# A change to a kernel

A Trainium2 kernel in raw Bass. Each change is traced through the code before it is run; then its result is given, and at the end why.

## The inputs

From the reference program:

~~~python
kernel_name = 'mk_hybrid_d2_jaxref_r8_0ae5a7'
~~~

The reference program's inputs, by name, type and shape:

~~~text
L0_attn_a_x: float32 [1, 2048, 128]
L0_attn_a_W_in: float32 [512, 128]
L0_attn_a_conv_w: float32 [256, 1, 4]
L0_attn_a_conv_b: float32 [256]
L0_attn_a_W_B: float32 [64, 256]
L0_attn_a_W_C: float32 [256, 64]
L0_attn_a_D_param: float32 [256]
L0_attn_a_W_out: float32 [128, 256]
L0_attn_a_ln_gamma: float32 [128]
L0_attn_a_ln_beta: float32 [128]
L0_attn_b_Wq: float32 [128, 128]
L0_attn_b_bq: float32 [128]
L0_attn_b_Wk: float32 [128, 128]
L0_attn_b_bk: float32 [128]
L0_attn_b_Wv: float32 [128, 128]
L0_attn_b_bv: float32 [128]
L0_attn_b_Wo: float32 [128, 128]
L0_attn_b_bo: float32 [128]
L0_attn_b_W1: float32 [128, 512]
L0_attn_b_b1: float32 [512]
L0_attn_b_W2: float32 [512, 128]
L0_attn_b_b2: float32 [128]
L0_attn_b_ln1_w: float32 [128]
L0_attn_b_ln1_b: float32 [128]
L0_attn_b_ln2_w: float32 [128]
L0_attn_b_ln2_b: float32 [128]
L0_ffn_Wr: float32 [128, 9]
L0_ffn_Wg: float32 [9, 128, 352]
L0_ffn_Wu: float32 [9, 128, 352]
L0_ffn_Wd: float32 [9, 352, 128]
L1_attn_a_Wq: float32 [128, 128]
L1_attn_a_Wk: float32 [128, 128]
L1_attn_a_Wv: float32 [128, 128]
L1_attn_a_Wo: float32 [128, 128]
L1_attn_b_bind_key: float32 [128]
L1_attn_b_unbind_key: float32 [128]
L1_attn_b_gate: float32 [1]
L1_attn_b_decay: float32 []
L1_ffn_norm1_w: float32 [128]
L1_ffn_norm2_w: float32 [128]
L1_ffn_wq: float32 [128, 128]
L1_ffn_wk: float32 [128, 128]
L1_ffn_wv: float32 [128, 128]
L1_ffn_wo: float32 [128, 128]
L1_ffn_router_w: float32 [128, 8]
L1_ffn_sh_gate: float32 [128, 256]
L1_ffn_sh_up: float32 [128, 256]
L1_ffn_sh_down: float32 [256, 128]
L1_ffn_e_gate: float32 [8, 128, 256]
L1_ffn_e_up: float32 [8, 128, 256]
L1_ffn_e_down: float32 [8, 256, 128]
~~~

## The kernel

This version passes the check below. Parts that the changes do not touch are left out, as marked.

~~~python
import concourse.bass as bass
from concourse import mybir
from contextlib import ExitStack
from functools import partial
fp32 = mybir.dt.float32
bf16 = mybir.dt.bfloat16
fp32r = mybir.dt.float32r
u32 = mybir.dt.uint32
ALU = mybir.AluOpType
ACT = mybir.ActivationFunctionType
AX = mybir.AxisListType
P = 128
N_TOK = 2048
D = 128
TILES = N_TOK // P
CHUNK = 512
CHUNKS = N_TOK // CHUNK
TPC = CHUNK // P
# ... lines 19 to 39 left out
    def after(self, n):
        return self.sem, self.at + n
    def passed(self, n):
        self.at = self.at + n
class Core:
# ... lines 45 to 49 left out
    def sbuf(self, name, shape, dt=fp32):
        return self.ctx.enter_context(self.nc.sbuf_tensor(name, shape, dt))
    def layer(self, buffers):
        held = ExitStack()
        self.layers = self.layers + 1
        made = {name: held.enter_context(self.nc.sbuf_tensor(f"{name}_{self.layers}", shape, dt))
                for name, shape, dt in buffers}
# ... lines 57 to 61 left out
class Chain:
    def __init__(self, engine, steps):
        self.engine = engine
# ... lines 65 to 70 left out
    def link(self, ins):
        self.mark(ins)
        self.engine.wait_ge(*self.steps.after(self.offset + self.n))
def along(row):
    return row.rearrange("p (o d) -> p o d", o=1).broadcast_to((P, TILES, D))
def bank(c, n, width=CHUNK):
    return c.ps[:, n * CHUNK:n * CHUNK + width]
# ... lines 78 to 115 left out
    def step(ins):
        ins.then_inc(built.sem, 1)
        n_built[0] += 1
        pool.wait_ge(*built.after(n_built[0]))
    def keep(view, width, base, coef, step_, fill):
        step(pool.affine_select(out=view, in_=view, compare_op=ALU.is_ge, fill=fill, base=base,
                                pattern=[[step_, width]], channel_multiplier=coef))
    step(pool.tensor_copy(c.ident16[:], c.ident[:]))
    step(pool.memset(c.flip[:], 0.0))
    for total in (0, D):
        step(pool.affine_select(out=c.flip[:], in_=c.flip[:], compare_op=ALU.not_equal, fill=1.0,
                                base=-total, pattern=[[1, P]], channel_multiplier=1))
    step(pool.iota(c.expert_ids_i[:], pattern=[[1, 16]], base=0, channel_multiplier=0))
    step(pool.tensor_copy(c.expert_ids[:], c.expert_ids_i[:]))
    for n, back in enumerate(WINDOWS):
        for first in (False, True):
            m = c.mask_q[:, n, 1 if first else 0, :]
            step(pool.memset(m, 0.0))
            keep(m, 2 * P, P, 1, -1, MASKED)
            keep(m, 2 * P, back - P, -1, 1, MASKED)
            if first:
                keep(m, 2 * P, -P, 0, 1, MASKED)
        m = c.mask_k[:, n, :]
        step(pool.memset(m, 0.0))
        keep(m, 2 * P, 0, -1, 1, MASKED)
        keep(m, 2 * P, back, 1, -1, MASKED)
    return n_built[0]
def load_later_constants(c, sp):
    n_loaded = 0
    loaded = c.count("const_later_loaded")
    def load(dst, src):
        sp.dma_start(dst, src).then_inc(loaded.sem, 16)
    columns = [(name, dst) for name, dst in c.columns.items() if not name.startswith("L0_attn_a")]
    for name, dst in columns:
        for n in range(dst.shape[1]):
            load(dst[:, n:n + 1], c.i[name][n * P:(n + 1) * P].rearrange("(p o) -> p o", o=1))
            n_loaded += 1
    for name, dst in c.rows.items():
        if not name.startswith("L0_attn_a"):
            load(dst, c.i[name].partition_broadcast(P))
            n_loaded += 1
    load(c.w1[:], c.i["L0_attn_b_W1"])
    load(c.w2[:], c.i["L0_attn_b_W2"].rearrange("(n p) d -> p n d", p=P))
    load(c.router0[:], c.i["L0_ffn_Wr"])
    load(c.router1[:], c.i["L1_ffn_router_w"])
    n_loaded += 4
    for n, name in enumerate(c.proj_names):
        load(c.proj[:, n, :], c.i[name])
        n_loaded += 1
    for s, name in enumerate(("bind", "unbind")):
        key = c.i[f"L1_attn_b_{name}_key"].rearrange("(o n) -> o n", o=1)
        for half in range(2):
            load(c.keys_twice[s:s + 1, half * D:(half + 1) * D], key)
            n_loaded += 1
    sp.wait_ge(*loaded.after(16 * n_loaded))
    return n_loaded
def later_constants_stage(c):
    n_loaded = [0]
    n_built = [0]
    with c.nc.Block() as block:
        @block.sync
        def _(sp):
            n_loaded[0] = load_later_constants(c, sp)
        @block.gpsimd
        def _(pool):
            n_built[0] = build_later_constants(c, pool)
    c.count("const_later_loaded").passed(16 * n_loaded[0])
    c.count("const_later_built").passed(n_built[0])
def norm_stage(c, src, dst, rms=False, transpose=False, scale=None, shift=None, first=False, router=None, onto=None,
               experts=None):
    nc = c.nc
    eps = RMS_EPS if rms else LN_EPS
    chain_s = c.count("dve_chain")
    stats_ready = c.count("norm_stats_ready")
    rstd_ready = c.count("norm_rstd_ready")
    tile_ready = c.count("norm_tile_ready")
    bank_ready = c.count("norm_bank_ready")
    bank_taken = c.count("norm_bank_taken")
    links = [0]
    logits_ready = c.count("router_logits_ready")
# ... lines 196 to 201 stand in the diff
            def statistics(g):
                tiles = slice(g * TPC, (g + 1) * TPC)
                for t in range(g * TPC, (g + 1) * TPC):
                    ins = nc.vector.bn_stats(c.bn[:, t, :], src[:, t, :])
                chain.link(ins)
                for t in range(g * TPC, (g + 1) * TPC):
                    ins = nc.vector.bn_aggr(c.mv[:, t, :], c.bn[:, t, :])
                if rms:
                    chain.link(ins)
                    mean = c.mv[:, tiles, 0]
                    chain.link(nc.vector.tensor_tensor(c.mean2[:, tiles], mean, mean, ALU.mult))
                    ins = nc.vector.tensor_tensor(c.mv[:, tiles, 1], c.mv[:, tiles, 1], c.mean2[:, tiles], ALU.add)
                ins.then_inc(stats_ready.sem, 1)
            def normalise(g):
                dve.wait_ge(*rstd_ready.after(2 * (g + 1)))
                for t in range(g * TPC, (g + 1) * TPC):
                    if rms:
                        ins = nc.vector.tensor_scalar(dst[:, t, :], src[:, t, :], c.rstd[:, t:t + 1], None, ALU.mult)
                    else:
                        ins = nc.vector.tensor_scalar(dst[:, t, :], src[:, t, :], c.mv[:, t, 0:1], c.rstd[:, t:t + 1],
                                                      ALU.subtract, ALU.mult)
                    ins.then_inc(tile_ready.sem, 1)
            lag = 2 if router is None else 1
            for g in range(CHUNKS + lag):
                if g < CHUNKS:
# ... lines 227 to 232 stand in the diff
            for g in range(CHUNKS):
                tiles = slice(g * TPC, (g + 1) * TPC)
                pool.wait_ge(*stats_ready.after(g + 1))
                pool.tensor_scalar(c.rstd[:, tiles], c.mv[:, tiles, 1], eps, None, ALU.add).then_inc(rstd_ready.sem, 1)
                pool.wait_ge(*rstd_ready.after(2 * g + 1))
                pool.tensor_tensor(c.rstd[:, tiles], c.rstd[:, tiles], c.minus_half[:, tiles], ALU.pow)\
                    .then_inc(rstd_ready.sem, 1)
            if onto is not None:
                pool.tensor_tensor(onto[:], onto[:], src[:], ALU.add).then_inc(summed.sem, 1)
        if experts is not None:
            @block.sync
            def _(sp):
                for p in range(2):
                    load_expert(c, sp, p, [w[p] for w in experts])
        if first:
            @block.sync
            def _(sp):
                n_loaded[0] = load_first_layer(c, sp)
        def route(pe, k):
            pe.wait_ge(*bank_taken.after(k + 1))
            E = router.shape[1]
            for t in range(k * TPC, (k + 1) * TPC):
                ins = nc.tensor.matmul(bank(c, 6)[:, t * 16:t * 16 + E], c.ht[:, t * P:(t + 1) * P], router[:, 0:E],
                                       start=True, stop=True)
            ins.then_inc(logits_ready.sem, 1)
        if transpose:
            @block.tensor
            def _(pe):
                for t in range(TILES):
                    pe.wait_ge(*tile_ready.after(t + 1))
                    out = bank(c, t // TPC)[:, (t % TPC) * P:(t % TPC + 1) * P]
                    ins = nc.tensor.transpose(out, dst[:, t, :], c.ident[:])
                    if t % TPC == TPC - 1:
                        ins.then_inc(bank_ready.sem, 1)
                        if router is not None and t > TPC:
                            route(pe, t // TPC - 1)
                if router is not None:
                    route(pe, CHUNKS - 1)
            @block.scalar
            def _(act):
                for b in range(CHUNKS):
                    act.wait_ge(*bank_ready.after(b + 1))
                    out = c.ht[:, b * CHUNK:(b + 1) * CHUNK]
                    if scale is None:
                        nc.scalar.activation(out, bank(c, b), ACT.Copy).then_inc(bank_taken.sem, 1)
                    else:
                        nc.scalar.activation(out, bank(c, b), ACT.Identity, scale=scale,
                                             bias=shift if shift is not None else 0.0).then_inc(bank_taken.sem, 1)
    chain_s.passed(links[0])
    stats_ready.passed(CHUNKS)
    rstd_ready.passed(2 * CHUNKS)
    tile_ready.passed(TILES)
    if router is not None:
        logits_ready.passed(CHUNKS)
    if onto is not None:
        summed.passed(1)
    if first:
        c.count("const_first_layer_loaded").passed(16 * n_loaded[0])
    if transpose:
        bank_ready.passed(CHUNKS)
        bank_taken.passed(CHUNKS)
def state_space_stage(c):
    nc = c.nc
    proj_ready = c.count("ss_proj_ready")
    proj_taken = c.count("ss_proj_taken")
    conv_ready = c.count("ss_conv_ready")
    u_ready = c.count("ss_u_ready")
    bu_ready = c.count("ss_bu_ready")
    bu_taken = c.count("ss_bu_taken")
    state_ready = c.count("ss_state_ready")
    y_ready = c.count("ss_y_ready")
    y_taken = c.count("ss_y_taken")
    out_ready = c.count("ss_out_ready")
    added = c.count("ss_added")
    chain_s = c.count("dve_chain")
    blocks = INNER // P
    xin, u, gate = c.big[:, 0:2, :], c.big[:, 2:4, :], c.big[:, 4:6, :]
    bu, state = c.bu, c.state
    PAD = TAPS - 1
    beta_added = c.count("ss_beta_added")
    links = [0]
    n_loaded = [0]
    n_built = [0]
    with nc.Block() as block:
        @block.sync
        def _(sp):
            n_loaded[0] = load_later_constants(c, sp)
        @block.gpsimd
        def _(pool):
            n_built[0] = build_later_constants(c, pool)
            pool.tensor_tensor(c.x[:], c.x[:], along(c.rows["L0_attn_a_ln_beta"]), ALU.add).then_inc(beta_added.sem, 1)
        @block.tensor
        def _(pe):
            def project(k):
                for b in range(2 * blocks):
                    n = k * 2 * blocks + b
                    if n >= 8:
                        pe.wait_ge(*proj_taken.after(n - 7))
                    nc.tensor.matmul(bank(c, n % 8), c.w_in[:, b * P:(b + 1) * P],
                                     c.ht[:, k * CHUNK:(k + 1) * CHUNK], start=True, stop=True).then_inc(proj_ready.sem, 1)
            def into_state(k):
                pe.wait_ge(*u_ready.after(blocks * (k + 1)))
                if k >= 2:
                    pe.wait_ge(*bu_taken.after(k - 1))
                for b in range(blocks):
                    ins = nc.tensor.matmul(bank(c, k % 2)[0:STATE, :], c.w_b[:, b, :], u[:, b, k * CHUNK:(k + 1) * CHUNK],
# ... lines 339 to 348 left out
            def output(k):
# ... lines 350 to 352 left out
                for t in range(k * TPC, (k + 1) * TPC):
                    for b in range(blocks):
                        ins = nc.tensor.matmul(bank(c, 6 + k % 2)[:, (t % TPC) * P:(t % TPC + 1) * P],
# ... lines 356 to 399 left out
        def _(dve):
            chain = Chain(dve, chain_s)
            def conv(k):
# ... lines 403 to 407 left out
                for back in range(1, TAPS):
                    chain.link(ins)
# ... lines 410 to 423 left out
            def gated(k):
# ... lines 425 to 429 left out
                chain.link(ins)
# ... lines 431 to 433 left out
            def add(k):
                dve.wait_ge(*out_ready.after(k + 1))
                tiles = c.h[:, k * TPC:(k + 1) * TPC, :]
                nc.vector.tensor_tensor(tiles, tiles, bank(c, 6 + k % 2).rearrange("p (t d) -> p t d", d=D), ALU.add).then_inc(added.sem, 1)
            chain.link(nc.vector.memset(c.decay[:], 0.95))
# ... lines 439 to 448 left out
            links[0] = chain.n
# ... lines 450 to 464 left out
def add_stage(c, dst, term, scale_row=None):
# ... lines 466 to 468 left out
    with nc.Block() as block:
        @block.vector
        def _(dve):
            chain = Chain(dve, chain_s)
            if scale_row is not None:
                chain.link(nc.vector.tensor_tensor(term[:], term[:], along(scale_row), ALU.mult))
            chain.link(nc.vector.tensor_tensor(dst[:], dst[:], term[:], ALU.add))
            links[0] = chain.n
    chain_s.passed(links[0])
def hologram_stage(c):
# ... lines 479 to 489 left out
    with nc.Block() as block:
# ... lines 491 to 501 left out
        def _(pe):
# ... lines 503 to 510 left out
            for t in range(TILES):
                ins = nc.tensor.matmul(bank(c, 4 + t // TPC)[:, (t % TPC) * P:(t % TPC + 1) * P],
                                       c.big[:, 0, t * P:(t + 1) * P], c.circ_a[:], start=True, stop=True)
                if t % TPC == TPC - 1:
                    ins.then_inc(out_ready.sem, 1)
        @block.vector
        def _(dve):
# ... lines 518 to 524 left out
            nc.vector.tensor_tensor_scan(c.big[:, 0, :], c.decay[:, 0:1].broadcast_to((P, N_TOK)), c.ht[:], 0.0,
                                         ALU.mult, ALU.add).then_inc(scan_ready.sem, 1)
            for k in range(CHUNKS):
                dve.wait_ge(*out_ready.after(k + 1))
                tiles = c.h[:, k * TPC:(k + 1) * TPC, :]
                nc.vector.tensor_tensor(tiles, tiles, bank(c, 4 + k).rearrange("p (t d) -> p t d", d=D), ALU.add).then_inc(added.sem, 1)
# ... lines 531 to 533 left out
def project_stage(c, w, bq=None, bk=None, bv=None):
# ... lines 535 to 545 left out
    with nc.Block() as block:
        @block.tensor
        def _(pe):
            for n in range(2):
                for k in range(CHUNKS):
                    nc.tensor.matmul(bank(c, n * CHUNKS + k), c.proj[:, w + n, :], c.ht[:, k * CHUNK:(k + 1) * CHUNK],
                                     start=True, stop=True).then_inc(qk_ready.sem, 1)
            for t in range(TILES):
                if t % TPC == 0:
                    pe.wait_ge(*q_taken.after(2 * (t // TPC + 1)))
                ins = nc.tensor.matmul(bank(c, t // TPC)[:, (t % TPC) * P:(t % TPC + 1) * P], c.ht[:, t * P:(t + 1) * P],
                                       c.proj[:, w + 2, :], start=True, stop=True)
                if t % TPC == TPC - 1:
                    ins.then_inc(v_ready.sem, 1)
        @block.scalar
        def _(act):
# ... lines 562 to 568 left out
            for k in range(CHUNKS):
                act.wait_ge(*v_ready.after(k + 1))
                nc.scalar.activation(c.v[:, k * TPC:(k + 1) * TPC, :].rearrange("p t d -> p (t d)"), bank(c, k),
# ... lines 572 to 614 left out
def heads_stage(c, window=None, biases=()):
# ... lines 616 to 633 left out
    before = BEFORE[window] if not full else 0
# ... lines 635 to 643 left out
    def step_tensor(pe, p, i, with_max, with_exp):
# ... lines 645 to 697 left out
        def pv_window():
            v = c.v_head[:, 1 - p]
            half = EXP_UNITS * (1 - p)
            for j in range(TPC):
                if with_max and j >= 2:
                    shift_rows(pe, s, j - 2)
                for own in range(2):
                    for g in range(4):
                        t = TPC * g + j
# ... lines 707 to 754 left out
    def shift_rows(pe, s, k):
# ... lines 756 to 759 left out
        for j in range(TPC):
            ins = nc.tensor.matmul(bank(c, SHIFT_BANKS[k])[SHIFT_AT:SHIFT_AT + PARTS, j * P:(j + 1) * P],
                                   c.shift[:, :, k * TPC + j], c.ident16[:], start=True, stop=True)
# ... lines 763 to 928 left out
def fetch_outputs(c, engine, n, k):
    at = OUT_ROWS * k + n * HD
    return engine.dma_start(c.big[0:(HEADS - 2) * HD, n, k * CHUNK:(k + 1) * CHUNK], c.out_dram[0:HEADS - 2, at:at + HD, :])
def fetch_late_output(c, engine, n, head):
    rows = c.out_dram[head].rearrange("(k r) q -> r k q", k=CHUNKS)[n * HD:(n + 1) * HD]
    return engine.dma_start(c.big[head * HD:(head + 1) * HD, n, :].rearrange("r (k q) -> r k q", k=CHUNKS), rows)
def output_stage(c, w, dst):
# ... lines 936 to 941 left out
    with nc.Block() as block:
# ... lines 943 to 951 left out
        def _(dve):
# ... lines 953 to 958 left out
            for k in range(CHUNKS):
                dve.wait_ge(*out_ready.after(k + 1))
                tiles = dst[:, k * TPC:(k + 1) * TPC, :]
                nc.vector.tensor_tensor(tiles, tiles, bank(c, k).rearrange("p (t d) -> p t d", d=D), ALU.add).then_inc(added.sem, 1)
        @block.tensor
        def _(pe):
            for t in range(TILES):
                if t % TPC == 0:
                    pe.wait_ge(*ctx_ready.after(t // TPC + 1))
                ins = nc.tensor.matmul(bank(c, t // TPC)[:, (t % TPC) * P:(t % TPC + 1) * P], c.big[:, 0, t * P:(t + 1) * P],
                                       c.proj[:, w + 3, :], start=True, stop=True)
                if t % TPC == TPC - 1:
# ... lines 971 to 976 left out
def feed_forward_stage(c, dst):
# ... lines 978 to 983 left out
    with nc.Block() as block:
        @block.tensor
        def _(pe):
            def down(k):
# ... lines 988 to 990 left out
                for t in range(TPC):
# ... lines 992 to 995 left out
            for k in range(CHUNKS):
                for b in range(blocks):
# ... lines 998 to 1000 left out
                    nc.tensor.matmul(bank(c, n % 4), c.w1[:, b * P:(b + 1) * P], c.ht[:, k * CHUNK:(k + 1) * CHUNK],
# ... lines 1002 to 1015 left out
        def _(dve):
            for k in range(CHUNKS):
                dve.wait_ge(*out_ready.after(k + 1))
                tiles = dst[:, k * TPC:(k + 1) * TPC, :]
                nc.vector.tensor_tensor(tiles, tiles, bank(c, 4 + k % 2).rearrange("p (t d) -> p t d", d=D), ALU.add)\
# ... lines 1021 to 1025 left out
def load_expert(c, sp, p, weights):
    loaded = c.count(f"moe_weights_loaded_{p}")
    g, u, d = weights
    inner = g.shape[1]
# ... lines 1030 to 1035 left out
def experts_stage(c, router, soft_of_probs, gate_w, up_w, down_w, inner, shared=None):
# ... lines 1037 to 1059 left out
    E = router.shape[1]
# ... lines 1061 to 1082 left out
    def expert_tensor(pe, p, i):
# ... lines 1084 to 1094 left out
                ins.then_inc(ready.sem, 1)
        def down(k, tiles):
            if 0 in tiles:
                pe.wait_ge(*hid_ready.after(n * UNITS + (k + 1) * J))
                if k >= 2 or type(n) is not int or n > 0:
                    pe.wait_ge(*out_added.after(n * CHUNKS + k - 1))
            for t in tiles:
                for j in range(J):
                    m = sizes[j]
                    ins = nc.tensor.matmul(bank(c, 4 + k % 2)[:, t * P:(t + 1) * P], c.hid[0:m, k % 2, j, t * P:(t + 1) * P],
                                           c.wd[0:m, p, j, :], start=(j == 0), stop=(j == J - 1))
            if TPC - 1 in tiles:
                ins.then_inc(out_ready.sem, 1)
        for k in range(CHUNKS):
            if type(n) is int and n == 0:
                pe.wait_ge(*low_ready.after(k + 1))
            for j in range(J):
                up(k, j)
                if k:
                    down(k - 1, range(j * TPC // J, (j + 1) * TPC // J))
        down(CHUNKS - 1, range(TPC))
    def expert_scalar(act, p, i):
        n = 2 * i + p
        for unit in range(UNITS):
            m = sizes[unit % J]
            act.wait_ge(*gate_ready.after(n * UNITS + unit + 1))
            if unit >= 2 or type(n) is not int or n > 0:
                act.wait_ge(*hid_ready.after(n * UNITS + unit - 1))
            nc.scalar.activation(c.silu[0:m, unit % 2, :], bank(c, unit % 2)[0:m], ACT.Silu).then_inc(silu_ready.sem, 1)
            if type(n) is int and n == 0 and unit == J - 1:
                router_scalar(act)
            if unit == UNITS // 2 and (type(n) is not int or n < 2 * PAIRS):
                high_weights(act, 1 - p, i + p)
    def add(dve, p, n, k, weighted):
        dve.wait_ge(*out_ready.after(n * CHUNKS + k + 1))
        if k == 0 and weighted:
            dve.wait_ge(*cw_staged.after(n + 1))
        for t in range(TPC):
            tile = c.x[:, k * TPC + t, :]
            out = bank(c, 4 + k % 2)[:, t * P:(t + 1) * P]
            if weighted:
                ins = nc.vector.scalar_tensor_tensor(tile, out, c.cw_now[:, p, k * TPC + t:k * TPC + t + 1], tile,
                                                     ALU.mult, ALU.add)
            else:
                ins = nc.vector.tensor_tensor(tile, tile, out, ALU.add)
        ins.then_inc(out_added.sem, 1)
    def expert_vector(dve, p, i, weighted=True):
        n = 2 * i + p
        for k in range(CHUNKS):
            for j in range(J):
                unit = k * J + j
                m = sizes[j]
                dve.wait_ge(*silu_ready.after(n * UNITS + unit + 1))
                dve.wait_ge(*up_ready.after(n * UNITS + unit + 1))
                if j == 0 and (k >= 2 or type(n) is not int or n > 0):
                    dve.wait_ge(*out_ready.after(n * CHUNKS + k - 1))
                nc.vector.tensor_tensor(c.hid[0:m, k % 2, j, :], c.silu[0:m, unit % 2, :], bank(c, 2 + unit % 2)[0:m],
                                        ALU.mult).then_inc(hid_ready.sem, 1)
            if type(n) is int and n == 0 and k == 0:
                router_vector(dve)
            if k:
                add(dve, p, n, k - 1, weighted)
            elif type(n) is not int or n > 0:
                add(dve, 1 - p, n - 1, CHUNKS - 1, True)
    def expert_pool(pool, p, i):
        n = 2 * i + p
        if type(n) is not int or n > 1:
            pool.wait_ge(*out_added.after((n - 1) * CHUNKS))
        if type(n) is int and n == 0:
            pool.wait_ge(*cw_ready.after(1))
        src = c.cw[:, n, :] if type(n) is int else c.cw[:, bass.ds(n, 1), :].rearrange("p o t -> p (o t)")
        pool.tensor_copy(c.cw_now[:, p, :], src).then_inc(cw_staged.sem, 1)
    def router_scalar(act):
        act.wait_ge(*shifted_ready.after(1))
        nc.scalar.activation(c.probs[:, :, 0:E], c.logits[:, :, 0:E], ACT.Exp).then_inc(router_exp.sem, 1)
        act.wait_ge(*shifted_ready.after(2))
        nc.scalar.activation(c.top_gap[:], c.top_gap[:], ACT.Exp).then_inc(router_exp.sem, 1)
    def router_vector(dve):
        chain = Chain(dve, chain_s)
        v = nc.vector
# ... lines 1175 to 1187 stand in the diff
            chain.link(v.tensor_tensor(c.pick[:, :, 0:E], c.ids_wide(E), wide(c.top_f[:, :, 1:2]), ALU.is_equal))
            dve.wait_ge(*router_exp.after(1))
            chain.link(v.reduce_sum(c.total[:], c.probs[:, :, 0:E], AX.X))
            chain.link(v.reciprocal(c.total[:], c.total[:]))
            chain.link(v.tensor_tensor(c.pick[:, :, 0:E], c.pick[:, :, 0:E], c.probs[:, :, 0:E], ALU.mult))
            chain.link(v.reduce_sum(c.second[:], c.pick[:, :, 0:E], AX.X))
            chain.link(v.tensor_scalar(c.second[:], c.second[:], 1.0, None, ALU.subtract))
            v.tensor_tensor(c.top_gap[:], c.second[:], c.total[:], ALU.mult).then_inc(shifted_ready.sem, 1)
        else:
            v.tensor_tensor(c.top_gap[:], c.top[:, :, 1], c.top[:, :, 0], ALU.subtract).then_inc(shifted_ready.sem, 1)
        dve.wait_ge(*router_exp.after(2))
        chain.link(v.tensor_scalar(c.total[:], c.top_gap[:], 1.0, None, ALU.add))
        chain.link(v.reciprocal(c.total[:], c.total[:]))
        chain.link(v.tensor_tensor(c.second[:], c.top_gap[:], c.total[:], ALU.mult))
        out = c.cw[:, 0:E, :].rearrange("p e t -> p t e")
        for n, weight in enumerate((c.total, c.second)):
            chain.link(v.tensor_tensor(c.pick[:, :, 0:E], c.ids_wide(E), wide(c.top_f[:, :, n:n + 1]), ALU.is_equal))
            w3 = wide(weight[:].rearrange("p (t o) -> p t o", o=1))
            chain.link(v.tensor_tensor(c.probs[:, :, 0:E] if n else out, c.pick[:, :, 0:E], w3, ALU.mult))
        v.tensor_tensor(out, out, c.probs[:, :, 0:E], ALU.add).then_inc(cw_ready.sem, 1)
        links[0] = chain.n
    with nc.Block() as block:
        @block.sync
        def _(sp):
            with sp.Fori(1, PAIRS) as i:
                load(sp, 0, i)
                load(sp, 1, i)
            load(sp, 0, PAIRS, shared)
        @block.tensor
        def _(pe):
            expert_tensor(pe, 0, 0)
            expert_tensor(pe, 1, 0)
            with pe.Fori(1, PAIRS) as i:
                expert_tensor(pe, 0, i)
                expert_tensor(pe, 1, i)
            expert_tensor(pe, 0, PAIRS)
        @block.scalar
        def _(act):
            high_weights(act, 0, 0)
            for k in range(CHUNKS):
                cols = slice(k * CHUNK, (k + 1) * CHUNK)
                nc.scalar.activation(c.ht_part[:, 0, cols], c.ht[:, cols], ACT.Copy).then_inc(high_ready.sem, 1)
            expert_scalar(act, 0, 0)
            expert_scalar(act, 1, 0)
            with act.Fori(1, PAIRS) as i:
                expert_scalar(act, 0, i)
                expert_scalar(act, 1, i)
            expert_scalar(act, 0, PAIRS)
        @block.vector
        def _(dve):
            for k in range(CHUNKS):
                cols = slice(k * CHUNK, (k + 1) * CHUNK)
                dve.wait_ge(*high_ready.after(k + 1))
                nc.vector.tensor_tensor(c.ht_part[:, 1, cols], c.ht[:, cols], c.ht_part[:, 0, cols], ALU.subtract)\
                    .then_inc(low_ready.sem, 1)
            expert_vector(dve, 0, 0)
            expert_vector(dve, 1, 0)
            with dve.Fori(1, PAIRS) as i:
                expert_vector(dve, 0, i)
                expert_vector(dve, 1, i)
            expert_vector(dve, 0, PAIRS, weighted=shared is None)
            add(dve, 0, 2 * PAIRS, CHUNKS - 1, shared is None)
        @block.gpsimd
        def _(pool):
            low_weights(pool, 0, 0)
            low_weights(pool, 1, 0)
            expert_pool(pool, 0, 0)
            expert_pool(pool, 1, 0)
            with pool.Fori(1, PAIRS) as i:
                low_weights(pool, 0, i)
                expert_pool(pool, 0, i)
                low_weights(pool, 1, i)
                expert_pool(pool, 1, i)
            low_weights(pool, 0, PAIRS)
            if shared is None:
                expert_pool(pool, 0, PAIRS)
    N = 2 * PAIRS + 1
    for p in range(2):
        weights_loaded[p].passed((PAIRS + 1 - p) * LOADS * 16)
    for s, n in ((weights_high, N * 2), (weights_split, N * SPLITS), (high_ready, CHUNKS), (low_ready, CHUNKS),
# ... lines 1268 to 1282 left out
def hybrid_stack(nc, i, out, layers="abcdefgh"):
    with ExitStack() as ctx:
# ... lines 1285 to 1289 left out
        c.ht = c.sbuf("ht", [P, N_TOK])
# ... lines 1291 to 1307 left out
        c.logits = c.sbuf("logits", [P, TILES, 16])
        c.probs = c.sbuf("probs", [P, TILES, 16])
        c.pick = c.sbuf("pick", [P, TILES, 16])
        c.top = c.sbuf("top", [P, TILES, 8])
        c.top_i = c.sbuf("top_i", [P, TILES, 8], u32)
# ... lines 1313 to 1340 left out
        c.ps = ctx.enter_context(nc.psum_tensor("ps", [P, 8 * CHUNK], fp32))
# ... lines 1342 to 1355 left out
        def experts(norm, router, soft_of_probs, weights, inner, shared=None):
# ... lines 1357 to 1361 left out
            with held:
# ... lines 1363 to 1365 left out
                norm(router=router, experts=[i[w] for w in weights])
                experts_stage(c, router, soft_of_probs, *(i[w] for w in weights), inner,
# ... lines 1368 to 1431 left out
def kernel(**inputs):
# ... lines 1433 to 1438 left out
    for name, a in inputs.items():
# ... lines 1440 to 1444 left out
        aps[name] = nc.dram_tensor(f"in_{name}_dram", a.shape, _mybir.dt.from_np(a.dtype), kind="ExternalInput").ap()
# ... lines 1446 to 1449 left out
~~~

## The check

Each version is built for the chip and then run in the instruction-level simulator with its race detector on. The run must end, and the outputs must be finite and agree with the reference within bounds. A version can fail by a data race, a semaphore race, a deadlock, NaN or inf, wrong values, a read of memory that it has not written, or a refusal by the build. The simulator fills memory that was never written with NaN and refuses most reads of bytes that still belong to an earlier tile.

## Change 1, to the kernel above

~~~diff
--- before.py
+++ after.py
@@ -196,6 +196,18 @@
     summed = c.count("norm_onto_summed")
     n_loaded = [0]
     with nc.Block() as block:
+        def rank(chain):
+            E = router.shape[1]
+            for k in range(CHUNKS):
+                tiles = range(k * TPC, (k + 1) * TPC)
+                chain.engine.wait_ge(*logits_ready.after(k + 1))
+                logits = bank(c, 6, TILES * 16).rearrange("p (t e) -> p t e", e=16)[:, k * TPC:(k + 1) * TPC, 0:E]
+                chain.link(nc.vector.tensor_copy(c.logits[:, k * TPC:(k + 1) * TPC, 0:E], logits))
+                for t in tiles:
+                    ins = nc.vector.max(c.top[:, t, :], c.logits[:, t, 0:E])
+                chain.link(ins)
+                for t in tiles:
+                    nc.vector.max_index(c.top_i[:, t, :], c.top[:, t, :], c.logits[:, t, 0:E])
         @block.vector
         def _(dve):
             chain = Chain(dve, chain_s)
@@ -227,6 +239,8 @@
                     statistics(g)
                 if g >= lag:
                     normalise(g - lag)
+            if router is not None:
+                rank(chain)
             links[0] = chain.n
         @block.gpsimd
         def _(pool):
@@ -1175,13 +1189,6 @@
         logits = c.logits[:, :, 0:E]
         def wide(a):
             return a.broadcast_to((P, TILES, E))
-        chain.link(v.tensor_copy(logits, bank(c, 6, TILES * 16).rearrange("p (t e) -> p t e", e=16)[:, :, 0:E]))
-        for t in range(TILES):
-            ins = v.max(c.top[:, t, :], c.logits[:, t, 0:E])
-        chain.link(ins)
-        for t in range(TILES):
-            ins = v.max_index(c.top_i[:, t, :], c.top[:, t, :], c.logits[:, t, 0:E])
-        chain.link(ins)
         v.tensor_tensor(logits, logits, wide(c.top[:, :, 0:1]), ALU.subtract).then_inc(shifted_ready.sem, 1)
         chain.link(v.tensor_copy(c.top_f[:], c.top_i[:, :, 0:2]))
         if soft_of_probs:
~~~

### Trace

1. The diff, hunk by hunk.
 - Hunk 1 adds `rank(chain)` in `norm_stage`. For k = 0..3 it waits on `logits_ready`, reads PSUM bank 6, and writes `c.logits`, `c.top` and `c.top_i`, using `chain` increments.
 - Hunk 2 calls `rank(chain)` on the Vector queue after the statistics/normalise loop when a router is present, before `links[0] = chain.n`.
 - Hunk 3 removes from `router_vector` the whole copy out of bank 6, the 16 `max`, the 16 `max_index` and three links.

2. Constants: TILES = 16, CHUNK = 512, CHUNKS = 4, TPC = 4. `bank(c, 6, TILES * 16)` is `c.ps[:, 3072:3328]`, 256 fp32, 1024 bytes of one 2 KiB bank. Viewed as `p t e` it has 16 tiles of 16 columns. Group k takes columns 64k to 64k+63 of the bank. The destination slice is `c.logits[:, 4k:4k+4, 0:E]`, from `[P, TILES, 16]`, so the shapes agree. Vector may read PSUM, and the copy has a single PSUM input. `max` and `max_index` take the same per-tile operands as in the removed lines. Operands are legal.

3. Is each group's data written before its read? In `route(pe, k)` four matmuls write `bank(c, 6)[:, t * 16:t * 16 + E]` for t = 4k..4k+3, and the last does `ins.then_inc(logits_ready.sem, 1)`. The reader does `wait_ge(*logits_ready.after(k + 1))`. For k=0, value 1 follows tiles 0..3; for k=2, value 3 follows tiles 8..11; for k=3, value 4 follows tiles 12..15. The Trainium skill's TensorE page says matmuls complete in program order, so one increment on the last covers the four. Own-group data dependence closes.

4. Are the increments ambiguous? Only `route` on TensorE raises `logits_ready` in the printed lines, four in all, and `logits_ready.passed(CHUNKS)` moves the base by 4 afterwards. The wait values match exactly.

5. Could the new waits deadlock? Vector reaches `rank` after the loop over `range(CHUNKS + lag)`, lag = 1, so `normalise(0..3)` have all been issued and `tile_ready` reaches 16. TensorE needs `tile_ready` and `bank_taken`; ScalarE needs `bank_ready`. None of these needs anything from `rank`. GpSimd needs `stats_ready`, already issued. No cycle.

6. Chain counting: per group `rank` links twice, one for the copy and one for the last `max`, so 8 links. They precede `links[0] = chain.n`, and `chain_s.passed(links[0])` follows the block. In `router_vector` a fresh `Chain` sets its own `links[0]` after its last link. The bookkeeping balances.

7. Same-engine hazards inside a group: the copy is linked before `max` reads `c.logits`. The link on the fourth `max` stands before the first `max_index`, and the Vector queue is a strict FIFO, so its completion covers the earlier three. The `max_index` instructions write `c.top_i` and are followed by the next group's copy into other bytes of `c.logits`. Nothing overlaps there.

8. The last `max_index` is unlinked. Its reader comes later: `v.tensor_copy(c.top_f[:], c.top_i[:, :, 0:2])`, and so does the subtraction that overwrites `logits`, which it reads. Both sit in `experts_stage`, in a different `nc.Block()`. What the block exit does is not printed. Other stages also carry results across it, as `normalise` does into `dst` with a `tile_ready` increment for which Vector never waits. That suggests an ordering at the exit, without proving it. This place is a small open risk.

9. Hunk 3: the removed lines carried no semaphore wait other than their links. `c.logits`, `c.top` and `c.top_i` are named buffers allocated in `hybrid_stack`, outside the stages. Their bytes are now written under the same names in the norm stage. The first instruction, `logits - top`, finds all 16 tiles written. The later top_f copy, the `is_equal` and the exponentials see the same values as before.

10. What else touches bank 6 while `rank` reads it? TensorE's order is: transposes t=0..7, then `route(0)` at t = 7 (`t % TPC == TPC - 1` and `t > TPC`); t=8..11, `route(1)`; t=12..15, `route(2)`; after the loop, `route(3)`. All four groups write bank 6, on all 128 partitions, so all four quadrants. The transposes use banks 0..3 only.

11. Is Vector's copy of group 0 held until `route(1)`, `route(2)` and `route(3)` are done? It waits for `logits_ready` at base+1 only. That is met after `route(0)`. Vector gets there after issuing `normalise(3)`, whose last `tile_ready` increment is exactly what lets TensorE run the transpose of t=15. `route(2)` comes after that transpose, and `route(3)` after `bank_taken` reaches 4. Hence, when Vector begins reading columns 0..63, TensorE still has at least `route(2)` and `route(3)` to write, at columns 128..191 and 192..255 of the same bank.

12. Does anything on TensorE's side hold those writes back? `route` waits only for `bank_taken`, raised by ScalarE after the copies from banks 0..3. There is no semaphore from `rank` to TensorE. For k=1, the copy after base+2 is likewise unordered with `route(2)` and `route(3)`; for k=2, with `route(3)`; only k=3 is free, because all writes have completed.

13. Do disjoint columns close it? The Trainium skill's page on PSUM says that two engines on one bank and 32-partition quadrant collide even at disjoint columns, and gives the rule to guard by bank and quadrant, not by address. Before the change the bank 6 reads stood in the following stage; now they stand beside the writes. The pair Vector-read, TensorE-write on bank 6 is unordered for three of four groups. This is a PSUM bank conflict.

14. Weighing: arithmetic, counts, shapes and lifetimes hold, and there is no hang. The block-exit question in step 8 is minor and would be met later. The conflict on bank 6 is absent from the ordering on every schedule, and the timing in step 11 makes actual overlap likely. The forecast is a race report for bank 6 in the first norm stage that has a router, before any output is compared.

Verdict before the run: it fails with a data race (chance of passing: 9 in 100).

### Result

The version failed with a data race.

~~~text
PsumBankConflict: PSUM bank conflict (core 0): DVE READ(ps) and the earlier PE WRITE(ps) both use PSUM bank 6, partitions 0-31, and nothing orders them: the earlier instruction is PE instruction #100 and engine DVE is only synchronized with PE instructions through #92.
Prior Instruction I-893 :  PE Matmult out=[dt.float32@ps_set+3184:[[4096, 128], [1, 9]]] in=[dt.float32@router0_set:[[9, 128], [1, 9]], dt.float32@ht_set+896:[[2048, 128], [1, 128]]] start_tensor_calc=True stop_tensor_calc=True tile_size=(128, 128) tile_position=(0, 0)  update:S[router_logits_ready]++1
Current Instruction I-783 : DVE TensorCopy wait:S[router_logits_ready]>=1 out=[dt.float32@logits_set:[[256, 128], [16, 4], [1, 9]]] in=[dt.float32@ps_set+3072:[[4096, 128], [16, 4], [1, 9]]]  update:S[dve_chain]++1
~~~

## Trying a fix

Steps 10 to 13 found this. `ps+3184` is bank 6, column 112: tile 7, last matmul of `route(1)`, PE #100. Vector's `>=1` copy at `ps+3072` is ordered only through #92, the end of `route(0)`. Each group needs its own bank; 4 to 7 keep the overlap.

~~~diff
--- before.py
+++ after.py
@@ -202,5 +202,5 @@
                 tiles = range(k * TPC, (k + 1) * TPC)
                 chain.engine.wait_ge(*logits_ready.after(k + 1))
-                logits = bank(c, 6, TILES * 16).rearrange("p (t e) -> p t e", e=16)[:, k * TPC:(k + 1) * TPC, 0:E]
+                logits = bank(c, 4 + k, TILES * 16).rearrange("p (t e) -> p t e", e=16)[:, k * TPC:(k + 1) * TPC, 0:E]
                 chain.link(nc.vector.tensor_copy(c.logits[:, k * TPC:(k + 1) * TPC, 0:E], logits))
                 for t in tiles:
@@ -267,5 +267,5 @@
             E = router.shape[1]
             for t in range(k * TPC, (k + 1) * TPC):
-                ins = nc.tensor.matmul(bank(c, 6)[:, t * 16:t * 16 + E], c.ht[:, t * P:(t + 1) * P], router[:, 0:E],
+                ins = nc.tensor.matmul(bank(c, 4 + k)[:, t * 16:t * 16 + E], c.ht[:, t * P:(t + 1) * P], router[:, 0:E],
                                        start=True, stop=True)
             ins.then_inc(logits_ready.sem, 1)
~~~

Group k is now written and read only in bank 4 + k, and the existing wait for k + 1 covers all its writes. Transposes stay in banks 0 to 3, and column 3840 is below 4096. The experts stage reuses banks 4 and 5, but `down` there waits for `hid_ready`, which Vector raises after these copies. The remaining risk is the unlinked last `max_index` at the block exit; the unwaited final `add` of the experts suggests that the exit orders it. Chance of passing: 88 in 100.

The patched version passed the check.

The run confirms that bank `4 + k` per group clears the conflict; the patched version was not run on a chip. The patch cures the fault and keeps the change: `rank` stays in the norm stage with its wait per group, and the logits now take banks 4, 5 and 7 there besides bank 6. "Each group needs its own bank" is too strong: `logits_ready.after(CHUNKS)` would also order the reads, at the cost of the overlap. That the block exit orders the last `max_index` is a guess, since what the exit does is not printed.

## Why change 1 failed

The rule is the one on the Trainium skill's PSUM page: guard by bank and quadrant, not by address. Before the change the read stood in `router_vector`, in a later block than all four `route` calls; what orders the two blocks is not printed.

A chip would be harmed where the accesses overlap: the page gives `PSUM_COLLISION` and mostly wrong data for colliding reads.

The trace in hindsight. The forecast of a data race was right. Steps 10 to 13 decided it and hold. Step 11 stresses `route(2)` and `route(3)`, while the message names a write of `route(1)`, which the step's opening question also lists. Step 8 rested on a block exit that is not printed; the patched version keeps the same unlinked last `max_index`, so the check accepts it, which settles nothing about the chip.

To carry over. When a PSUM read is moved into the stage where TensorE still fills the same bank in groups, check that every write to that bank and quadrant, not only to its own columns, is ordered before or after the read, by a wait on either side, or give the groups separate banks.
